# A change to a kernel

A Trainium2 kernel in raw Bass. Each change is traced through the code before it is run; then its result is given, and at the end why.

## The inputs

From the reference program:

~~~python
kernel_name = 'mk_xattn_ffn_d4_seqx_r4_b090d6'
~~~

The reference program's inputs, by name, type and shape:

~~~text
x: float32 [2, 1024, 256]
ctx_1024: float32 [2, 77, 256]
fside_Bx16xSxS2_0: float32 [2, 16, 1024, 77]
mask_Bx1xS2_ik0: int32 [2, 1, 77]
mask_Bx1xSxS2_bf0: bool [2, 1, 1024, 77]
L0_xattn_Wq: float32 [1024, 256]
L0_xattn_bq: float32 [1024]
L0_xattn_Wk: float32 [1024, 256]
L0_xattn_bk: float32 [1024]
L0_xattn_Wv: float32 [1024, 256]
L0_xattn_bv: float32 [1024]
L0_xattn_Wo: float32 [256, 1024]
L0_xattn_bo: float32 [256]
L0_ffn_W_in: float32 [256, 1024]
L0_ffn_b_in: float32 [1024]
L0_ffn_W_out: float32 [1024, 256]
L0_ffn_b_out: float32 [256]
L1_xattn_Wq: float32 [256, 256]
L1_xattn_Wk: float32 [256, 256]
L1_xattn_Wv: float32 [256, 256]
L1_xattn_Wo: float32 [256, 256]
L1_xattn_W1: float32 [1024, 256]
L1_xattn_b1: float32 [1024]
L1_xattn_W2: float32 [256, 1024]
L1_xattn_b2: float32 [256]
L1_xattn_g1: float32 [256]
L1_xattn_be1: float32 [256]
L1_xattn_g2: float32 [256]
L1_xattn_be2: float32 [256]
L1_ffn_ln1_g: float32 [256]
L1_ffn_ln1_b: float32 [256]
L1_ffn_w_qkv: float32 [256, 768]
L1_ffn_b_qkv: float32 [768]
L1_ffn_w_o: float32 [256, 256]
L1_ffn_b_o: float32 [256]
L1_ffn_ln2_g: float32 [256]
L1_ffn_ln2_b: float32 [256]
L1_ffn_gate_w: float32 [256, 8]
L1_ffn_gate_b: float32 [8]
L1_ffn_W1: float32 [8, 256, 1024]
L1_ffn_b1: float32 [8, 1024]
L1_ffn_W2: float32 [8, 1024, 256]
L1_ffn_b2: float32 [8, 256]
L2_ffn_Wg: float32 [256, 8]
L2_ffn_bg: float32 [8]
L2_ffn_W1: float32 [8, 256, 1024]
L2_ffn_b1: float32 [8, 1024]
L2_ffn_W2: float32 [8, 1024, 256]
L2_ffn_b2: float32 [8, 256]
L3_xattn_wq: float32 [256, 256]
L3_xattn_bq: float32 [256]
L3_xattn_wk: float32 [256, 256]
L3_xattn_bk: float32 [256]
L3_xattn_wv: float32 [256, 256]
L3_xattn_bv: float32 [256]
L3_xattn_wo: float32 [256, 256]
L3_xattn_bo: float32 [256]
L3_ffn_Wr: float32 [256, 8]
L3_ffn_br: float32 [8]
L3_ffn_W1: float32 [8, 256, 1024]
L3_ffn_W2: float32 [8, 1024, 256]
~~~

## The kernel

This version passes the check below. Parts that the changes do not touch are left out, as marked.

~~~python
from contextlib import ExitStack, nullcontext
import concourse.bass as bass
from concourse import mybir
ALU = mybir.AluOpType
ACT = mybir.ActivationFunctionType
F32 = mybir.dt.float32
BF16 = mybir.dt.bfloat16
I32 = mybir.dt.int32
U8 = mybir.dt.uint8
AX = mybir.AxisListType.X
P = 128
BATCH, SEQ, D = 2, 1024, 256
TOK = BATCH * SEQ
NT = TOK // P
KD = D // P
KEYS = 77
MAIN = 64
REST = KEYS - MAIN
HEADS, DK = 16, 16
# ... lines 20 to 22 left out
CH = 512
NCH = TOK // CH
ROW = D + EXPERTS
PLACES = (EXPERTS * NT + 2) * P
RING = 4
# ... lines 28 to 32 left out
class Core:
    def __init__(self, nc, ctx, dram):
        self.nc, self.dram = nc, dram
        sb = lambda name, shape, dt=F32: ctx.enter_context(nc.sbuf_tensor(name, shape, dt))
        self.x = sb("x_resid", [P, NT, D])
        self.rows = sb("x_norm", [P, NT, ROW])
# ... lines 39 to 41 left out
        self.ident = sb("ident", [P, P])
        self.ps = ctx.enter_context(nc.psum_tensor("banks", [P, 8, CH], F32))
# ... lines 44 to 47 left out
    def semaphore(self, ctx, name):
# ... lines 49 to 60 left out
    core.inputs_in = core.lasting_semaphore("inputs_in")
# ... lines 62 to 64 left out
class Loads:
    def __init__(self, core, ctx, name):
        self.core, self.ctx, self.name = core, ctx, name
        self.arrived, self.total = core.lasting_semaphore(f"{name}_in"), 0
        self.at = {}
    def place(self, n, shape, dt=F32):
        self.at[n] = self.ctx.enter_context(self.core.nc.sbuf_tensor(f"{self.name}_{n}", shape, dt))
# ... lines 72 to 74 left out
    def load(self, n, shape, source, dt=F32):
        self.at[n] = self.ctx.enter_context(self.core.nc.sbuf_tensor(f"{self.name}_{n}", shape, dt))
# ... lines 77 to 87 left out
def layer_norm(core, name, src, dst, dstT=None, affineT=None, gain=None, shift=None, first=False, fetch=None):
    nc = core.nc
    with ExitStack() as ctx:
        sb = lambda n, shape, dt=F32: ctx.enter_context(nc.sbuf_tensor(f"{name}_{n}", shape, dt))
        sem = lambda n: core.semaphore(ctx, f"{name}_{n}")
# ... lines 93 to 215 left out
        sb = lambda n, shape, dt=F32: ctx.enter_context(core.nc.sbuf_tensor(f"qw_{n}", shape, dt))
# ... lines 217 to 230 left out
def query_softmax_attention(core, w, quant):
    nc, dram, ps = core.nc, core.dram, core.ps
    W = BATCH * KEYS
    SCALE = 64 ** -0.5
    with ExitStack() as ctx:
        sb = lambda n, shape, dt=F32: ctx.enter_context(nc.sbuf_tensor(f"a0_{n}", shape, dt))
        sem = lambda n: core.semaphore(ctx, f"a0_{n}")
# ... lines 238 to 244 left out
        mx, tmp, nb = sb("mx", [KEYS, BATCH]), sb("tmp", [KEYS, BATCH]), sb("nb", [KEYS, BATCH])
        sums, rs = sb("sums", [KEYS, BATCH]), sb("rs", [KEYS, BATCH])
        kv_mm, k_sb, v_sb, g_mm, g_sb = sem("kv_mm"), sem("k_sb"), sem("v_sb"), sem("g_mm"), sem("g_sb")
        s_mm, chain, bias_ready, exp_done, v_ready, y_mm, y_sb = (
            sem("s_mm"), sem("chain"), sem("bias"), sem("exp"), sem("v"), sem("y_mm"), sem("y_sb"))
        w_in_whole, wT_mm, wT_sb = sem("w_in_whole"), sem("wT_mm"), sem("wT_sb")
        block = core.stage(ctx)
        @block.tensor
        def _(pe):
            for i, (part, wt) in enumerate(((w.keys, wkT), (w.values, wvT))):
# ... lines 255 to 259 left out
                mm.then_inc(kv_mm, 1)
# ... lines 261 to 271 left out
            pe.wait_ge(v_sb, FB // 2)
# ... lines 273 to 279 left out
            for b in range(BATCH):
                if b:
                    pe.wait_ge(wT_sb, b)
                for f in range(FB):
                    mm = pe.transpose(ps[:, 6 + f // 4, (f % 4) * P:(f % 4 + 1) * P], quant.w_inT[:, f, b * P:(b + 1) * P], core.ident[:])
# ... lines 285 to 289 left out
                mm.then_inc(s_mm, 1)
            pe.wait_ge(wT_sb, KD)
            for b in range(BATCH):
                pe.wait_ge(exp_done, b + 1)
                pe.wait_ge(v_ready, b + 1)
                for t in range(NT // BATCH):
                    n = b * 8 + t
                    if n >= 4:
                        pe.wait_ge(y_sb, n - 3)
                    pe.matmul(ps[:, 4 + n % 4, 0:D], ET[:, b, t * P:(t + 1) * P], vo[:, b, :], start=True, stop=True).then_inc(y_mm, 1)
        @block.scalar
        def _(act):
            w.keys.wait(act)
            act.wait_ge(kv_mm, 1)
# ... lines 304 to 308 left out
            act.wait_ge(kv_mm, 2)
            for f in range(FB):
                ins = act.activation(vT[:, f, :], ps[:, 4 + f // 2, (f % 2) * W:(f % 2 + 1) * W], ACT.Identity, bias=bv[:, f:f + 1])
                if f % 2:
                    ins.then_inc(v_sb, 1)
            act.wait_ge(g_mm, 1)
            act.copy(gT[:], ps[:, 0:KD, 0:W]).then_inc(g_sb, 1)
            act.wait_ge(g_mm, 2)
            act.copy(cT[:], ps[0:KEYS, 2:4, 0]).then_inc(g_sb, 1)
            for k in range(KD):
                act.wait_ge(wT_mm, k + 1)
                act.copy(quant.w_in[:, k, :].rearrange("p (c n) -> p c n", n=CH), ps[:, 6:8, :]).then_inc(wT_sb, 1)
            for b in range(BATCH):
                act.wait_ge(bias_ready, b + 1)
                act.activation(ET[:, b, :], ps[0:KEYS, 2 * b:2 * b + 2, :], ACT.Exp, bias=nb[:, b:b + 1], scale=SCALE,
                               accum_out=sums[:, b:b + 1]).then_inc(exp_done, 1)
        @block.vector
        def _(dve):
            count = [0]
            def link(ins):
                count[0] += 1
                ins.then_inc(chain, 1)
                dve.wait_ge(chain, count[0])
            def weight_scales(i, wt):
                half = slice(i * FB, (i + 1) * FB)
                link(dve.tensor_reduce(quant.amax[:, half], wt[:], AX, ALU.max, apply_absolute_value=True))
                link(dve.tensor_scalar(quant.amax[:, half], quant.amax[:, half], 1e-8, None, ALU.max))
                link(dve.reciprocal(quant.scale[:, half], quant.amax[:, half]))
# ... lines 337 to 354 left out
            link(dve.tensor_tensor(core.x[:], core.x[:], bo[:].unsqueeze(1).broadcast_to([P, NT, D]), ALU.add))
# ... lines 356 to 358 left out
            for b in range(BATCH):
                col = slice(b, b + 1)
                dve.wait_ge(s_mm, b + 1)
                link(dve.tensor_reduce(mx[:, col], ps[0:KEYS, 2 * b:2 * b + 2, :], mybir.AxisListType.XY, ALU.max))
                link(dve.tensor_scalar(tmp[:, col], mx[:, col], cT[:, col], -1.0, ALU.add, ALU.mult))
                link(dve.tensor_scalar(tmp[:, col], tmp[:, col], cT[:, col], None, ALU.add))
                dve.tensor_scalar(nb[:, col], tmp[:, col], SCALE, None, ALU.mult).then_inc(bias_ready, 1)
            for b in range(BATCH):
                dve.wait_ge(exp_done, b + 1)
                link(dve.reciprocal(rs[:, b:b + 1], sums[:, b:b + 1]))
                dve.tensor_scalar(vo[:, b, :], vo[:, b, :], rs[:, b:b + 1], None, ALU.mult).then_inc(v_ready, 1)
            for n in range(NT):
                dve.wait_ge(y_mm, n + 1)
                dve.tensor_tensor(core.x[:, n, :], core.x[:, n, :], ps[:, 4 + n % 4, 0:D], ALU.add).then_inc(y_sb, 1)
def quantised_ffn(core, quant):
    nc, dram, ps = core.nc, core.dram, core.ps
    x, xn, xnT = core.x, core.xn, core.xnT
    with ExitStack() as ctx:
        sb = lambda n, shape, dt=F32: ctx.enter_context(nc.sbuf_tensor(f"q_{n}", shape, dt))
        sem = lambda n: core.semaphore(ctx, f"q_{n}")
# ... lines 379 to 387 left out
        stats_done, moments_done, std_done, rstd_done, tile_normed = sem("stats"), sem("moments"), sem("std"), sem("rstd"), sem("normed")
        chain, xT_mm, xT_sb, xmax_done, xred, scales_done, xq_done = (
            sem("chain"), sem("xT_mm"), sem("xT_sb"), sem("xmax"), sem("xred"), sem("scales"), sem("xq"))
        h_mm, h_sb, hred, hmax_done, hq_done, bias_done, y_mm, y_sb = (
            sem("h_mm"), sem("h_sb"), sem("hred"), sem("hmax"), sem("hq"), sem("bias"), sem("y_mm"), sem("y_sb"))
        block = core.stage(ctx)
        @block.gpsimd
        def _(pool):
# ... lines 396 to 398 left out
            pool.tensor_tensor(x[:], x[:], quant.b_out[:].unsqueeze(1).broadcast_to([P, NT, D]), ALU.add).then_inc(bias_done, 1)
# ... lines 400 to 402 left out
        def _(dve):
            count = [0]
            def link(ins):
                count[0] += 1
                ins.then_inc(chain, 1)
                dve.wait_ge(chain, count[0])
            def scales_of(s, top):
                link(dve.tensor_scalar(s[:, 0:1], s[:, 0:1], 1e-8, None, ALU.max))
                link(dve.reciprocal(s[:, 1:2], s[:, 0:1]))
# ... lines 412 to 421 left out
            def hidden_maxima(c):
                for f in range(FB):
                    n = c * FB + f
                    dve.wait_ge(h_sb, n + 1)
                    dve.tensor_reduce(hmaxes[:, n:n + 1], hid[:, f, c * CH:(c + 1) * CH], AX, ALU.max, apply_absolute_value=True).then_inc(hmax_done, 1)
# ... lines 427 to 438 left out
            dve.reciprocal(rstd[:], std[:]).then_inc(rstd_done, 1)
# ... lines 440 to 447 left out
            dve.tensor_reduce(xmax[:], xmaxes[:], AX, ALU.max).then_inc(xmax_done, 1)
# ... lines 449 to 458 left out
            dve.tensor_reduce(hmax[:], hmaxes[:], AX, ALU.max).then_inc(hmax_done, 1)
# ... lines 460 to 464 left out
            for t in range(NT):
                if t + 4 < NT:
                    round_hidden(t + 4)
                dve.wait_ge(y_mm, t + 1)
                dve.scalar_tensor_tensor(x[:, t, :], ps[:, 4 + t % 4, 0:D], hs[:, 3:4], x[:, t, :], ALU.mult, ALU.add).then_inc(y_sb, 1)
        @block.tensor
        def _(pe):
            for g in range(NCH):
                pe.wait_ge(tile_normed, 4 * g + 4)
                for k in range(KD):
                    for j in range(4):
                        mm = pe.transpose(ps[:, 2 * g + k, j * P:(j + 1) * P], xn[:, 4 * g + j, k * P:(k + 1) * P], core.ident[:])
# ... lines 477 to 489 left out
            for t in range(NT):
                pe.wait_ge(hq_done, t + 1)
                if t >= 4:
                    pe.wait_ge(y_sb, t - 3)
                for f in range(FB):
                    mm = pe.matmul(ps[:, 4 + t % 4, 0:D], hid[:, f, t * P:(t + 1) * P], quant.w_out[:, f, :], start=(f == 0), stop=(f == FB - 1))
                mm.then_inc(y_mm, 1)
        @block.scalar
        def _(act):
            act.wait_ge(moments_done, NT + 1)
            act.activation(std[:], moments[:, :, 1], ACT.Sqrt).then_inc(std_done, 1)
            for g in range(NCH):
                for k in range(KD):
                    act.wait_ge(xT_mm, KD * g + k + 1)
                    act.copy(xnT[:, k, g * CH:(g + 1) * CH], ps[:, 2 * g + k, :]).then_inc(xT_sb, 1)
# ... lines 505 to 510 left out
def load_headed_cross_attention(core, ctx, name, wqT, wkT, wvT, woT, mask=None, bq=None, bk=None, bv=None):
    loads = Loads(core, ctx, name)
    for n, a in (("wk", wkT), ("wv", wvT), ("wq", wqT), ("wo", woT)):
        loads.load(n, [P, KD, D], a.rearrange("(k p) d -> p k d", p=P))
    loads.load("head_of", [P, 8], core.dram["head_of"])
    loads.load("rest_of", [8 * REST, 8], core.dram["rest_of"])
    if bq is not None:
        loads.load("bq", [P, KD], bq)
        loads.load("bk", [P, KD], bk)
        loads.load("bv", [P, D], bcast(bv, P))
    if mask is not None:
        loads.load("mask", [P, NT, KEYS], mask.rearrange("(t p) k -> p t k", p=P), U8)
    return loads
def headed_cross_attention(core, name, w, out, bias=None):
    nc, dram, ps = core.nc, core.dram, core.ps
    W = BATCH * KEYS
    HW = 4 * KEYS
    QUADS, QROWS = 4, 2 * DK
    with ExitStack() as ctx:
        sb = lambda n, shape, dt=F32: ctx.enter_context(nc.sbuf_tensor(f"{name}_{n}", shape, dt))
        sem = lambda n: core.semaphore(ctx, f"{name}_{n}")
        head_of, quarter_of = w["head_of"], sb("quarter_of", [P, 2])
# ... lines 533 to 546 stand in the diff
            mt, bt = w["mask"], sb("bt", [P, NT, KEYS])
        projection_bias = "bq" in w.at
# ... lines 549 to 558 stand in the diff
            w.wait(sp)
            if bias is not None:
                for t in range(NT):
                    if t >= 3:
                        sp.wait_ge(s_sb, t - 2)
                    sp.dma_start(bt[:, t % 3, :, :], bias[t]).then_inc(bias_in[t % 3], 16)
        @block.gpsimd
        def _(pool):
            by_batch = core.ctxT[:].rearrange("p k (b n) -> p k b n", b=BATCH)
# ... lines 568 to 582 stand in the diff
            def link(ins):
                count[0] += 1
                ins.then_inc(chain, 1)
                dve.wait_ge(chain, count[0])
            w.wait(dve)
            if bias is None:
                link(dve.tensor_scalar(bt[:], mt[:], -3e38, 3e38, ALU.mult, ALU.add))
                link(dve.scalar_tensor_tensor(bt[:], mt[:], NEG, bt[:], ALU.mult, ALU.add))
            link(dve.tensor_reduce(quarter_of[:], head_of[:].rearrange("p (j h) -> p h j", h=2), AX, ALU.max))
            link(dve.tensor_scalar(quarter_of[:], quarter_of[:], DK ** -0.5, None, ALU.mult))
            dve.wait_ge(kv_mm, 1)
            for k in range(KD):
                keys = ps[:, k, 0:W].rearrange("p (b n) -> p b n", b=BATCH)
                for h in range(2):
                    if projection_bias:
                        dve.tensor_scalar(kbd[:, :, k, h, :], keys, bkT[:, k:k + 1], quarter_of[:, h:h + 1], ALU.add, ALU.mult).then_inc(kbd_done, 1)
# ... lines 599 to 623 stand in the diff
                dve.wait_ge(s_mm, t + 1)
                if t >= 2:
                    dve.wait_ge(exp_done, t - 1)
                if bias is not None:
                    dve.wait_ge(bias_in[t % 3], 16 * (t // 3 + 1))
                    by_quad = lambda v: v.rearrange("p (k r h) n -> p r k (h n)", k=KD, r=QUADS)
                    ins = dve.tensor_tensor(by_quad(s[:, i, :, :]), ps[:, 0:QUADS, 0:HW].rearrange("p r (k c) -> p r k c", k=KD),
                                            by_quad(bt[:, t % 3, :, :]), ALU.add)
                else:
                    for k in range(KD):
                        half = s[:, i, 8 * k:8 * k + 8, :].rearrange("p (r h) n -> p r h n", r=QUADS)
# ... lines 635 to 661 stand in the diff
            add_projection(NT - 1)
        @block.scalar
        def _(act):
            w.wait(act)
            for n in range(KD * NCH):
                act.wait_ge(q_mm, n + 1)
                out_, in_ = qT[:, n // NCH, (n % NCH) * CH:(n % NCH + 1) * CH], ps[:, 4 + n % 4, :]
                if projection_bias:
                    act.activation(out_, in_, ACT.Identity, bias=bqT[:, n // NCH:n // NCH + 1]).then_inc(q_sb, 1)
                else:
                    act.copy(out_, in_).then_inc(q_sb, 1)
            def exponential(t):
# ... lines 674 to 688 stand in the diff
                    act.wait_ge(pT_mm, 3 * t + q + 1)
# ... lines 690 to 700 stand in the diff
            for k2 in range(KD):
                for k in range(KD):
                    mm = pe.matmul(ps[:, k2, 0:W], w["wk"][:, k, k2 * P:(k2 + 1) * P], core.ctxT[:, k, :], start=(k == 0), stop=(k == KD - 1))
            mm.then_inc(kv_mm, 1)
            pe.wait_ge(ctx_done, 2 * KD)
            for b in range(BATCH):
                for k in range(KD):
                    pe.matmul(ps[:, 2 + b, 0:D], ctx_main[:, k, b].rearrange("p h n -> p (h n)"), w["wv"][:, k, :],
                              start=(k == 0), stop=(k == KD - 1))
                for k in range(KD):
                    mm = pe.matmul(ps[0:8 * REST, 2 + b, D:2 * D], ctx_rest[:, k, b].rearrange("p h n -> p (h n)"), w["wv"][:, k, :],
                                   start=(k == 0), stop=(k == KD - 1))
            mm.then_inc(kv_mm, 1)
            for n in range(KD * NCH):
                k2, c = n // NCH, n % NCH
                if n >= 4:
                    pe.wait_ge(q_sb, n - 3)
                for k in range(KD):
                    mm = pe.matmul(ps[:, 4 + n % 4, :], w["wq"][:, k, k2 * P:(k2 + 1) * P], core.xnT[:, k, c * CH:(c + 1) * CH],
                                   start=(k == 0), stop=(k == KD - 1))
                mm.then_inc(q_mm, 1)
            pe.wait_ge(q_sb, KD * NCH)
            pe.wait_ge(kbd_done, 2 * KD)
            pe.wait_ge(v_sb, 1)
            def scores(t):
                if t:
                    pe.wait_ge(s_sb, t)
                for k in range(KD):
                    for r in range(QUADS):
                        rows = slice(r * QROWS, (r + 1) * QROWS)
# ... lines 731 to 745 stand in the diff
            scores(0)
# ... lines 747 to 752 stand in the diff
                    if n >= 2:
# ... lines 754 to 782 stand in the diff
    loads.load("ctx", [KEYS, BATCH, D], core.dram["ctx"].rearrange("b k d -> k b d"))
    loads.load("mask", [P, BATCH, KEYS], bcast(core.dram["mask_ik"], P), I32)
    return loads
def plain_cross_attention(core, inputs):
    nc, dram, ps = core.nc, core.dram, core.ps
    with ExitStack() as ctx:
        sb = lambda n, shape, dt=F32: ctx.enter_context(nc.sbuf_tensor(f"a2_{n}", shape, dt))
        sem = lambda n: core.semaphore(ctx, f"a2_{n}")
        ctx_sb, mi = inputs["ctx"], inputs["mask"]
        mf = sb("mf", [P, BATCH, KEYS])
        s, p = sb("s", [P, NT, KEYS]), sb("p", [P, NT, KEYS])
        mx, sums, rs = sb("mx", [P, NT]), sb("sums", [P, NT]), sb("rs", [P, NT])
        pT = sb("pT", [KEYS, NT, P])
        s_mm, chain, s_ready, exp_done, rs_done, pT_mm, pT_sb, y_mm, y_sb = (
            sem(x) for x in ("s_mm", "chain", "s_ready", "exp", "rs", "pT_mm", "pT_sb", "y_mm", "y_sb"))
        block = core.stage(ctx)
        PER = 4
        @block.sync
# ... lines 801 to 803 left out
        def _(pe):
            for t in range(NT):
# ... lines 806 to 808 left out
                if t % PER == PER - 1:
                    mm.then_inc(s_mm, 1)
            inputs.wait(pe)
            pe.wait_ge(exp_done, NT)
            for g in range(NT // 4):
                for j in range(4):
                    mm = pe.transpose(ps[0:KEYS, 4 + g, j * P:(j + 1) * P], p[:, 4 * g + j, :], core.ident[:])
                mm.then_inc(pT_mm, 1)
            for t in range(NT):
                pe.wait_ge(pT_sb, t // 4 + 1)
                if t >= 4:
                    pe.wait_ge(y_sb, t - 3)
                pe.matmul(ps[:, t % 4, 0:D], pT[:, t, :], ctx_sb[:, t // 8, :], start=True, stop=True).then_inc(y_mm, 1)
        @block.scalar
        def _(act):
            for t in range(NT):
                act.wait_ge(s_ready, t // 8 + 1)
                act.activation(p[:, t, :], s[:, t, :], ACT.Exp, accum_out=sums[:, t:t + 1]).then_inc(exp_done, 1)
            for g in range(NT // 4):
                act.wait_ge(pT_mm, g + 1)
                act.copy(pT[:, 4 * g:4 * g + 4, :], ps[0:KEYS, 4 + g, :].rearrange("p (t n) -> p t n", n=P)).then_inc(pT_sb, 1)
        @block.vector
        def _(dve):
            count = [0]
            def link(ins):
                count[0] += 1
                ins.then_inc(chain, 1)
                dve.wait_ge(chain, count[0])
            inputs.wait(dve)
            link(dve.tensor_scalar(mf[:], mi[:], NEG, None, ALU.mult))
            for b in range(BATCH):
                dve.wait_ge(s_mm, 2 * b + 2)
                sb_ = s[:, 8 * b:8 * b + 8, :]
                for c in range(2):
                    link(dve.scalar_tensor_tensor(s[:, 8 * b + 4 * c:8 * b + 4 * c + 4, :],
                                                  ps[:, 2 * b + c, 0:PER * KEYS].rearrange("p (t k) -> p t k", k=KEYS),
                                                  D ** -0.5, mf[:, b, :].unsqueeze(1).broadcast_to([P, 4, KEYS]), ALU.mult, ALU.add))
                link(dve.tensor_reduce(mx[:, 8 * b:8 * b + 8], sb_, AX, ALU.max))
                dve.tensor_tensor(sb_, sb_, mx[:, 8 * b:8 * b + 8].unsqueeze(2).broadcast_to([P, 8, KEYS]), ALU.subtract).then_inc(s_ready, 1)
            dve.wait_ge(exp_done, NT)
            link(dve.reciprocal(rs[:], sums[:]))
            for t in range(NT):
                dve.wait_ge(y_mm, t + 1)
                dve.scalar_tensor_tensor(core.x[:, t, :], ps[:, t % 4, 0:D], rs[:, t:t + 1], core.x[:, t, :],
                                         ALU.mult, ALU.add).then_inc(y_sb, 1)
def load_feed_forward(core, ctx, name, w1, b1, w2):
# ... lines 855 to 857 left out
    loads.load("w2", [P, FB, D], w2.rearrange("(f p) d -> p f d", p=P))
    return loads
def feed_forward(core, name, w, func, acc):
    nc, ps = core.nc, core.ps
    with ExitStack() as ctx:
        sem = lambda n: core.semaphore(ctx, f"{name}_{n}")
        hid = ctx.enter_context(nc.sbuf_tensor(f"{name}_hid", [P, 2, FB, CH], F32))
        h_mm, h_sb, y_mm, y_sb = sem("h_mm"), sem("h_sb"), sem("y_mm"), sem("y_sb")
# ... lines 866 to 868 left out
        def _(pe):
# ... lines 870 to 879 left out
            def second(c):
                pe.wait_ge(h_sb, (c + 1) * FB)
                for j in range(YB):
                    if c:
                        pe.wait_ge(y_sb, (c - 1) * YB + j + 1)
                    for f in range(FB):
                        mm = pe.matmul(ps[:, HB + j, 0:D], hid[:, c % 2, f, j * P:(j + 1) * P], w["w2"][:, f, :],
                                       start=(f == 0), stop=(f == FB - 1))
                    mm.then_inc(y_mm, 1)
# ... lines 889 to 894 left out
        def _(act):
            w.wait(act)
            for c in range(NCH):
                if c >= 2:
                    act.wait_ge(y_mm, (c - 1) * YB)
# ... lines 900 to 903 left out
        def _(dve):
            for t in range(NT):
                dve.wait_ge(y_mm, t + 1)
                dve.tensor_tensor(acc[:, t, :], acc[:, t, :], ps[:, HB + t % YB, 0:D], ALU.add).then_inc(y_sb, 1)
def routed_layer(core, name, kind, src, stream, func, gate_w, gate_b, w1, b1, w2, b2=None, affine=None, last=False):
    nc, dram, ps = core.nc, core.dram, core.ps
# ... lines 910 to 915 left out
    W = NT if local else S
    COLS = G * W if local else W
    with ExitStack() as ctx:
        sb = lambda n, shape, dt=F32: ctx.enter_context(nc.sbuf_tensor(f"{name}_{n}", shape, dt))
        sem = lambda n: core.semaphore(ctx, f"{name}_{n}")
        w1_sb, w2_sb = sb("w1", [P, EXPERTS, KD, FF]), sb("w2", [P, EXPERTS, FB, D])
# ... lines 922 to 924 left out
        if affine is not None:
            g_sb, s_sb = sb("gain", [P, KD]), sb("shift", [P, KD])
# ... lines 927 to 939 left out
        rows, rowsT = sb("rows", [P, RING, ROW]), sb("rowsT", [P, 2, KD, P])
# ... lines 941 to 943 left out
        early = rows[:].rearrange("p v d -> p (v d)")
# ... lines 945 to 948 left out
        before = y[:, 0, 0:P]
# ... lines 950 to 953 left out
        w8 = core.rows[:, :, D:D + EXPERTS]
# ... lines 955 to 961 left out
        past = rows[0:1].rearrange("p v d -> p (v d)")[:, 0:(S + 2) * (EXPERTS - 1)].rearrange("p (s e) -> p s e", e=EXPERTS - 1)
        w1_tile = xnT[:].rearrange("p u (k f) -> p u k f", k=KD)
        stats_done, moments_done, std_done, rstd_done, tile_normed = sem("stats"), sem("moments"), sem("std"), sem("rstd"), sem("normed")
        transposed, evac_act, evac_dve, added = sem("transposed"), sem("evac_act"), sem("evac_dve"), sem("added")
        params_in, stored, x_stored, pad_ready, made, x_in = (
            sem("params_in"), sem("stored"), sem("x_stored"), sem("pad_ready"), sem("made"), sem("x_in"))
        expert_in, experts_ready = [sem(f"expert_in{v}") for v in range(4)], sem("experts_ready")
        g_mm, chain, act_in, act_out, w_done, chosen_done, rank_mm = (
            sem("g_mm"), sem("chain"), sem("act_in"), sem("act_out"), sem("w"), sem("chosen"), sem("rank_mm"))
        b2_split, parts_done, lanes_done, table_mm, ids_done = (
            sem("b2_split"), sem("parts"), sem("lanes"), sem("table_mm"), sem("ids"))
        ids_in, ids_seen, tail_in, y_free, y_taken, acc_in = (
            sem("ids_in"), sem("ids_seen"), sem("tail"), sem("y_free"), sem("y_taken"), sem("acc_in"))
        rT_mm, rT_sb, h_mm, hT_sb, y_mm, y_sb, w1_in = (
            sem(n) for n in ("rT_mm", "rT_sb", "h_mm", "hT_sb", "y_mm", "y_sb", "w1_in"))
# ... lines 977 to 979 left out
        R_BANK, H_BANK, Y_BANK, RANK_BANK, TABLE_BANK = (0, 7), (1, 3), (5, 6), 5, 6
# ... lines 981 to 1002 left out
        def _(sp):
            for e in range(EXPERTS + 4):
# ... lines 1005 to 1007 left out
                if e < EXPERTS:
                    sp.dma_start(w1_sb[:, e, :, :], w1[e].rearrange("(k p) f -> p k f", p=P)).then_inc(expert_in[e % 4], 16)
                    sp.dma_start(w2_sb[:, e, :, :], w2[e].rearrange("(f p) d -> p f d", p=P)).then_inc(expert_in[e % 4], 16)
# ... lines 1011 to 1015 left out
        def _(pool):
# ... lines 1017 to 1021 left out
            pool.tensor_copy(ids[:, COLS:COLS + 3], pad_id[:].broadcast_to([P, 3])).then_inc(made, 1)
# ... lines 1023 to 1045 left out
            def gather(s, v):
                if local:
                    at = pool.value_load(column[0:1, bass.ds(s, 1)], min_val=0, max_val=COLS + 1)
                else:
                    at = s
                pool.tensor_copy(row_ids[:, v:v + 1], ids[:, bass.ds(at, 1)]).then_inc(ids_in, 1)
# ... lines 1052 to 1055 left out
            def add_rows(s, u, v, i, last_pair):
# ... lines 1057 to 1060 left out
                pool.wait_ge(y_sb, s + 3)
# ... lines 1062 to 1067 left out
            for s in range(3):
                with (pool.If(last_pair > 0) if s == 2 else nullcontext()):
                    at = pool.value_load(column[0:1, s:s + 1], min_val=0, max_val=COLS + 1) if local else s
# ... lines 1071 to 1080 left out
        def _(pe):
# ... lines 1082 to 1105 left out
            for g in range(G):
                pe.wait_ge(lanes_done, g + 1)
                for t in range(NT):
                    at = ps[:, TABLE_BANK, g * 2 * W:(g + 1) * 2 * W] if local else ps[:, TABLE_BANK, 0:2 * W]
# ... lines 1110 to 1165 left out
            def link(ins):
                count[0] += 1
                ins.then_inc(chain, 1)
                dve.wait_ge(chain, count[0])
# ... lines 1170 to 1388 left out
def self_attention(core, w, acc):
    nc, dram, ps = core.nc, core.dram, core.ps
    KT = SEQ // P
    NP = BATCH * HEADS // 2
    with ExitStack() as ctx:
        sb = lambda n, shape, dt=F32: ctx.enter_context(nc.sbuf_tensor(f"sa_{n}", shape, dt))
        sem = lambda n: core.semaphore(ctx, f"sa_{n}")
        parts = dram["scratch_parts"]
        parts_d = nc.dram_tensor("scratch_key_steps", (PARTS, D, BATCH * CH), BF16).ap()
        maxima = dram["scratch_max"]
        vh = sb("vh", [P, NT, HEADS, DK + 1])
        on = sb("on", [P, NT, D])
        with ExitStack() as c2:
# ... lines 1402 to 1407 left out
            mm_done, high_done, rest_done, middle_done, split, stored, v_mm, v_sb, ones = (
                sem2("mm"), sem2("high"), sem2("rest"), sem2("middle"), sem2("split"), [sem2("stored0"), sem2("stored1")],
# ... lines 1410 to 1495 left out
            def _(dve):
                def rest(n):
# ... lines 1498 to 1542 left out
        with ExitStack() as c3:
            sb3 = lambda n, shape, dt=F32: c3.enter_context(nc.sbuf_tensor(f"sh_{n}", shape, dt))
# ... lines 1545 to 1552 left out
            pT = sb3("pT", [P, 4, 2, CH])
            oT_sb_, rs = sb3("oT", [P, CH]), sb3("rs", [P, 4, 4])
# ... lines 1555 to 1557 left out
            a_mm, a_max, chain, m_split, mT_mm, mT_sb, b_mm, exp_done, pv_mm, oT_done, on_mm, on_done = (
# ... lines 1559 to 1597 left out
            def _(sp):
                def load_stack(s):
                    b, hp, u = s // (HEADS // 2), s % (HEADS // 2), s % U
                    rows = lambda w_, i: parts[w_, i, hp * 2 * DK:(hp + 1) * 2 * DK, b * SEQ:(b + 1) * SEQ].rearrange("(h p) n -> p h n", p=DK)
# ... lines 1602 to 1727 left out
                def link(ins):
                    count[0] += 1
                    ins.then_inc(chain, 1)
                    dve.wait_ge(chain, count[0])
# ... lines 1732 to 1790 left out
def token_projection(core, name, w, b, acc):
    nc, ps = core.nc, core.ps
    with ExitStack() as ctx:
        w_sb = ctx.enter_context(nc.sbuf_tensor(f"{name}_w", [P, KD, D], F32))
        b_sb = ctx.enter_context(nc.sbuf_tensor(f"{name}_b", [P, D], F32))
        loaded, bias_done, y_mm, y_sb = (core.semaphore(ctx, f"{name}_{n}") for n in ("loaded", "bias", "y_mm", "y_sb"))
# ... lines 1797 to 1819 left out
def add_to(core, name, dst, src, row=None):
    nc = core.nc
    with ExitStack() as ctx:
# ... lines 1823 to 1826 left out
        loaded = core.semaphore(ctx, f"{name}_loaded")
# ... lines 1828 to 1838 left out
def store_output(core):
    nc = core.nc
    with ExitStack() as ctx:
        stored = core.semaphore(ctx, "out_stored")
# ... lines 1843 to 1847 left out
def program(nc, dram, stages=range(1, 9)):
    with ExitStack() as ctx:
        core = Core(nc, ctx, dram)
# ... lines 1851 to 1863 left out
        if 3 in stages:
# ... lines 1865 to 1868 left out
            with ExitStack() as layer:
                affineT = load_affine(core, layer, "a3n", dram["L1_g1"], dram["L1_be1"])
                inputs = load_feed_forward(core, layer, "f1", dram["L1_W1T"], dram["L1_b1"], dram["L1_W2T"])
                with nc.sbuf_tensor("l1_h", [P, NT, D], F32) as h:
# ... lines 1873 to 1877 left out
        if 4 in stages:
            with ExitStack() as layer:
# ... lines 1880 to 1882 left out
                with nc.sbuf_tensor("l1f_h", [P, NT, D], F32) as h:
# ... lines 1884 to 1961 left out
def scratch(nc, dram):
# ... lines 1963 to 1965 left out
    dram["scratch_max"] = nc.dram_tensor("scratch_max", (PARTS, BATCH * HEADS // 2, 2, SEQ), BF16).ap()
# ... lines 1967 to 1978 left out
~~~

## The check

Each version is built for the chip and then run in the instruction-level simulator with its race detector on. The run must end, and the outputs must be finite and agree with the reference within bounds. A version can fail by a data race, a semaphore race, a deadlock, NaN or inf, wrong values, a read of memory that it has not written, or a refusal by the build. The simulator fills memory that was never written with NaN and refuses most reads of bytes that still belong to an earlier tile.

## Change 1, to the kernel above

~~~diff
--- before.py
+++ after.py
@@ -533,14 +533,16 @@
         qT = sb("qT", [P, KD, TOK])
         kbd = sb("kbd", [P, BATCH, KD, 2, KEYS])
         ctx_main, ctx_rest = sb("ctx_main", [P, KD, BATCH, 2, MAIN]), sb("ctx_rest", [P, KD, BATCH, 8, REST])
-        v_main, v_rest = sb("v_main", [P, BATCH, 8, 2, DK + 1]), sb("v_rest", [8 * REST, BATCH, 3, 8, DK + 1])
-        REST_AT = (0, 2)
+        v_main, v_rest = sb("v_main", [P, BATCH, 8, 2, DK]), sb("v_rest", [8 * REST, BATCH, 2, 8, DK])
         rest_of = w["rest_of"]
         s = sb("s", [P, 2, HEADS, KEYS])
         mx = sb("mx", [P, 2, HEADS])
-        e = sb("e", [P, 2, HEADS * KEYS])
+        WIDE = 80
+        e, halves = sb("e", [P, 2, HEADS, WIDE]), sb("halves", [P, 2, HEADS, WIDE // 2])
+        halved, rT_sb, rsT = sem("halved"), sem("rT_sb"), sb("rsT", [P, 2, KD * P])
         pT = sb("pT", [P, 2, 10, P])
-        rs, on, oT = sb("rs", [P, 2, HEADS]), sb("on", [P, 2, D]), sb("oT", [P, 2, KD, P])
+        sums, rs, oT = sb("sums", [P, 2, HEADS]), sb("rs", [P, 2, HEADS, DK]), sb("oT", [P, 2, KD, P])
+        rs_one, rs_wide = sb("rs_one", [P, 2, HEADS]), sem("rs_wide")
         if bias is not None:
             bt = sb("bt", [P, 3, HEADS, KEYS])
         else:
@@ -549,10 +551,10 @@
         if projection_bias:
             bqT, bkT, bv_bc = w["bq"], w["bk"], w["bv"]
         bias_in = [sem(f"bias{i}") for i in range(3)]
-        q_mm, q_sb, kv_mm, kbd_done, v_sb, ones_done, ctx_done = (
-            sem("q_mm"), sem("q_sb"), sem("kv_mm"), sem("kbd"), sem("v_sb"), sem("ones"), sem("ctx"))
-        s_mm, s_sb, chain, max_done, s_ready, exp_done, pT_mm, pT_sb, o_mm, o_sb, oT_mm, oT_sb, y_mm, y_sb = (
-            sem(x) for x in ("s_mm", "s_sb", "chain", "max", "s_ready", "exp", "pT_mm", "pT_sb", "o_mm", "o_sb", "oT_mm", "oT_sb", "y_mm", "y_sb"))
+        q_mm, q_sb, kv_mm, kbd_done, v_sb, zeros_done, ctx_done = (
+            sem("q_mm"), sem("q_sb"), sem("kv_mm"), sem("kbd"), sem("v_sb"), sem("zeros"), sem("ctx"))
+        s_mm, s_sb, chain, max_done, s_ready, exp_done, pT_mm, pT_sb, sums_done, rs_done, rT_mm, o_mm, oT_sb, y_mm, y_sb = (
+            sem(x) for x in ("s_mm", "s_sb", "chain", "max", "s_ready", "exp", "pT_mm", "pT_sb", "sums", "rs", "rT_mm", "o_mm", "oT_sb", "y_mm", "y_sb"))
         block = core.stage(ctx)
         @block.sync
         def _(sp):
@@ -568,15 +570,26 @@
             for k in range(KD):
                 pool.tensor_copy(ctx_main[:, k], by_batch[:, k, :, 0:MAIN].unsqueeze(2).broadcast_to([P, BATCH, 2, MAIN])).then_inc(ctx_done, 1)
                 pool.tensor_copy(ctx_rest[:, k], by_batch[:, k, :, MAIN:KEYS].unsqueeze(2).broadcast_to([P, BATCH, 8, REST])).then_inc(ctx_done, 1)
-            pool.memset(v_rest[:, :, 1], 0.0).then_inc(ones_done, 1)
-            pool.memset(v_main[:], 0.0).then_inc(ones_done, 1)
-            pool.wait_ge(ones_done, 2)
-            for h in range(2):
-                pool.memset(v_main[h * MAIN:(h + 1) * MAIN, :, :, h, DK:DK + 1], 1.0).then_inc(ones_done, 1)
-            for t in range(NT):
+            pool.memset(v_main[:], 0.0).then_inc(zeros_done, 1)
+            pool.memset(e[:, :, :, KEYS:WIDE], 0.0).then_inc(zeros_done, 1)
+            pool.wait_ge(zeros_done, 2)
+            def below_maximum(t):
                 pool.wait_ge(max_done, t + 1)
                 own = s[:, t % 2, :, :]
                 pool.tensor_tensor(own, own, mx[:, t % 2, :].unsqueeze(2).broadcast_to([P, HEADS, KEYS]), ALU.subtract).then_inc(s_ready, 1)
+            def row_sums(t):
+                pool.wait_ge(exp_done, t + 1)
+                if t >= 2:
+                    pool.wait_ge(sums_done, t - 1)
+                h, w2, w4 = halves[:, t % 2], WIDE // 2, WIDE // 4
+                pool.tensor_tensor(h, e[:, t % 2, :, 0:w2], e[:, t % 2, :, w2:WIDE], ALU.add).then_inc(halved, 1)
+                pool.wait_ge(halved, 2 * t + 1)
+                pool.tensor_tensor(h[:, :, 0:w4], h[:, :, 0:w4], h[:, :, w4:w2], ALU.add).then_inc(halved, 1)
+            below_maximum(0)
+            for t in range(NT):
+                if t + 1 < NT:
+                    below_maximum(t + 1)
+                row_sums(t)
         @block.vector
         def _(dve):
             count = [0]
@@ -599,25 +612,24 @@
                     else:
                         dve.tensor_scalar(kbd[:, :, k, h, :], keys, quarter_of[:, h:h + 1], None, ALU.mult).then_inc(kbd_done, 1)
             dve.wait_ge(kv_mm, 2)
-            dve.wait_ge(ones_done, 4)
+            dve.wait_ge(zeros_done, 2)
             for b in range(BATCH):
                 for h in range(2):
                     rows = slice(h * MAIN, (h + 1) * MAIN)
                     v = ps[rows, 2 + b, 0:D].rearrange("p (j h d) -> p j h d", h=2, d=DK)[:, :, h, :]
                     if projection_bias:
-                        link(dve.tensor_tensor(v_main[rows, b, :, h, 0:DK], v,
+                        link(dve.tensor_tensor(v_main[rows, b, :, h, :], v,
                                                bv_bc[rows].rearrange("p (j h d) -> p j h d", h=2, d=DK)[:, :, h, :], ALU.add))
                     else:
-                        link(dve.tensor_copy(v_main[rows, b, :, h, 0:DK], v))
+                        link(dve.tensor_copy(v_main[rows, b, :, h, :], v))
                 v = ps[0:8 * REST, 2 + b, D:2 * D].rearrange("p (g h d) -> p g h d", g=2, d=DK)
                 for g in range(2):
-                    own = v_rest[:, b, REST_AT[g], :, 0:DK]
+                    own = v_rest[:, b, g]
                     if projection_bias:
                         link(dve.tensor_tensor(own, v[:, g], bv_bc[0:8 * REST].rearrange("p (g h d) -> p g h d", g=2, d=DK)[:, g], ALU.add))
                     else:
                         link(dve.tensor_copy(own, v[:, g]))
                     link(dve.tensor_tensor(own, own, rest_of[:].unsqueeze(2).broadcast_to([8 * REST, 8, DK]), ALU.mult))
-                    link(dve.tensor_copy(v_rest[:, b, REST_AT[g], :, DK], rest_of[:]))
             dve.sem_inc(v_sb, 1)
             def scores(t):
                 i = t % 2
@@ -635,27 +647,39 @@
                         raw = ps[:, 0:QUADS, k * 2 * KEYS:(k + 1) * 2 * KEYS].rearrange("p r (h n) -> p r h n", h=2)
                         ins = dve.tensor_tensor(half, raw, bt[:, t, :].unsqueeze(1).unsqueeze(1).broadcast_to([P, QUADS, 2, KEYS]), ALU.min)
                 ins.then_inc(s_sb, 1)
+            def maxima(t):
                 dve.wait_ge(s_sb, t + 1)
-                dve.tensor_reduce(mx[:, i, :], s[:, i, :, :], AX, ALU.max).then_inc(max_done, 1)
+                dve.tensor_reduce(mx[:, t % 2, :], s[:, t % 2, :, :], AX, ALU.max).then_inc(max_done, 1)
+            def reciprocals(t):
+                dve.wait_ge(halved, 2 * t + 2)
+                dve.tensor_reduce(sums[:, t % 2, :], halves[:, t % 2, :, 0:WIDE // 4], AX, ALU.add).then_inc(sums_done, 1)
+                dve.wait_ge(sums_done, t + 1)
+                if t >= 2:
+                    dve.wait_ge(rT_mm, t - 1)
+                dve.reciprocal(rs_one[:, t % 2, :], sums[:, t % 2, :]).then_inc(rs_done, 1)
+                dve.wait_ge(rs_done, t + 1)
+                dve.tensor_copy(rs[:, t % 2], rs_one[:, t % 2, :].unsqueeze(2).broadcast_to([P, HEADS, DK])).then_inc(rs_wide, 1)
             def normalise(t):
-                i = t % 2
                 dve.wait_ge(o_mm, t + 1)
-                o = ps[:, 6, 0:HEADS * (DK + 1)].rearrange("p (h d) -> p h d", d=DK + 1)
-                link(dve.reciprocal(rs[:, i, :], o[:, :, DK]))
+                dve.wait_ge(rT_sb, t + 1)
                 if t >= 2:
-                    dve.wait_ge(oT_mm, t - 1)
-                dve.tensor_tensor(on[:, i, :].rearrange("p (h d) -> p h d", d=DK), o[:, :, 0:DK],
-                                  rs[:, i, :].unsqueeze(2).broadcast_to([P, HEADS, DK]), ALU.mult).then_inc(o_sb, 1)
+                    dve.wait_ge(y_mm, t - 1)
+                dve.tensor_tensor(oT[:, t % 2].rearrange("p k n -> p (k n)"), ps[:, 6, 0:KD * P], rsT[:, t % 2, :], ALU.mult).then_inc(oT_sb, 1)
             def add_projection(t):
                 dve.wait_ge(y_mm, t + 1)
                 dve.tensor_tensor(out[:, t, :], out[:, t, :], ps[:, 7, 0:D], ALU.add).then_inc(y_sb, 1)
             scores(0)
+            maxima(0)
             scores(1)
+            maxima(1)
             for t in range(NT):
                 if t:
                     normalise(t - 1)
                 if t + 2 < NT:
                     scores(t + 2)
+                reciprocals(t)
+                if t + 2 < NT:
+                    maxima(t + 2)
                 if t:
                     add_projection(t - 1)
             normalise(NT - 1)
@@ -674,15 +698,17 @@
                 act.wait_ge(s_ready, t + 1)
                 if t >= 2:
                     act.wait_ge(pT_mm, 3 * (t - 1))
-                main = e[:, t % 2, 0:HEADS * MAIN].rearrange("p (h k) -> p h k", k=MAIN)
-                rest = e[:, t % 2, HEADS * MAIN:HEADS * KEYS].rearrange("p (h k) -> p h k", k=REST)
-                act.activation(main, s[:, t % 2, :, 0:MAIN], ACT.Exp)
-                act.activation(rest, s[:, t % 2, :, MAIN:KEYS], ACT.Exp).then_inc(exp_done, 1)
-            def heads_transposed(t):
-                act.wait_ge(oT_mm, t + 1)
-                act.copy(oT[:, t % 2, :, :], ps[:, 7, D:2 * D].rearrange("p (k n) -> p k n", n=P)).then_inc(oT_sb, 1)
+                    act.wait_ge(halved, 2 * (t - 1))
+                act.activation(e[:, t % 2, :, 0:KEYS], s[:, t % 2, :, :], ACT.Exp).then_inc(exp_done, 1)
+            def reciprocals_turned(t):
+                act.wait_ge(rT_mm, t + 1)
+                if t >= 2:
+                    act.wait_ge(oT_sb, t - 1)
+                act.copy(rsT[:, t % 2, :], ps[:, 7, D:2 * D]).then_inc(rT_sb, 1)
             exponential(0)
             for t in range(NT):
+                if t:
+                    reciprocals_turned(t - 1)
                 if t >= 2:
                     act.wait_ge(o_mm, t - 1)
                 for q in range(3):
@@ -690,11 +716,9 @@
                     rows, blocks, at = (P, 4, 4 * (q - 1)) if q else (8 * REST, 2, 8)
                     act.copy(pT[0:rows, t % 2, at:at + blocks, :],
                              ps[0:rows, 4 + (3 * t + q) % 2, 0:blocks * P].rearrange("p (h n) -> p h n", n=P)).then_inc(pT_sb, 1)
-                if t:
-                    heads_transposed(t - 1)
                 if t + 1 < NT:
                     exponential(t + 1)
-            heads_transposed(NT - 1)
+            reciprocals_turned(NT - 1)
         @block.tensor
         def _(pe):
             w.wait(pe)
@@ -731,15 +755,17 @@
                         mm = pe.matmul(ps[:, r, k * 2 * KEYS:(k + 1) * 2 * KEYS], qT[rows, k, t * P:(t + 1) * P],
                                        kbd[rows, t // 8, k].rearrange("p h n -> p (h n)"), start=True, stop=True)
                 mm.then_inc(s_mm, 1)
-            def transpose_heads(t):
-                pe.wait_ge(o_sb, t + 1)
+            def turn_reciprocals(t):
+                pe.wait_ge(rs_wide, t + 1)
+                if t:
+                    pe.wait_ge(rT_sb, t)
+                for g in range(KD):
+                    mm = pe.transpose(ps[:, 7, D + g * P:D + (g + 1) * P], rs[:, t % 2, 8 * g:8 * g + 8, :].rearrange("p h d -> p (h d)"), core.ident[:])
+                mm.then_inc(rT_mm, 1)
+            def project(t):
+                pe.wait_ge(oT_sb, t + 1)
                 if t:
                     pe.wait_ge(y_sb, t)
-                for k in range(KD):
-                    mm = pe.transpose(ps[:, 7, D + k * P:D + (k + 1) * P], on[:, t % 2, k * P:(k + 1) * P], core.ident[:])
-                mm.then_inc(oT_mm, 1)
-            def project(t):
-                pe.wait_ge(oT_sb, t + 1)
                 for k in range(KD):
                     mm = pe.matmul(ps[:, 7, 0:D], oT[:, t % 2, k, :], w["wo"][:, k, :], start=(k == 0), stop=(k == KD - 1))
                 mm.then_inc(y_mm, 1)
@@ -747,6 +773,10 @@
             scores(1)
             for t in range(NT):
                 i = t % 2
+                if t:
+                    turn_reciprocals(t - 1)
+                if t + 2 < NT:
+                    scores(t + 2)
                 pe.wait_ge(exp_done, t + 1)
                 for q in range(3):
                     n = 3 * t + q
@@ -754,29 +784,27 @@
                         pe.wait_ge(pT_sb, n - 1)
                     for j in range(4 if q else 2):
                         if q:
-                            rows, at = P, (4 * (q - 1) + j) * P
+                            rows, block_of = P, e[:, i, 8 * (q - 1) + 2 * j:8 * (q - 1) + 2 * j + 2, 0:MAIN]
                         else:
-                            rows, at = 8 * REST, HEADS * MAIN + j * 8 * REST
-                        mm = pe.transpose(ps[0:rows, 4 + n % 2, j * P:(j + 1) * P], e[:, i, at:at + rows], core.ident[:])
+                            rows, block_of = 8 * REST, e[:, i, 8 * j:8 * j + 8, MAIN:KEYS]
+                        mm = pe.transpose(ps[0:rows, 4 + n % 2, j * P:(j + 1) * P], block_of, core.ident[:])
                     mm.then_inc(pT_mm, 1)
-                if t:
-                    transpose_heads(t - 1)
-                if t + 2 < NT:
-                    scores(t + 2)
                 if t:
                     project(t - 1)
                 pe.wait_ge(pT_sb, 3 * t + 1)
-                o, D1 = ps[:, 6, 0:HEADS * (DK + 1)], 8 * (DK + 1)
-                pe.matmul(o, pT[0:8 * REST, i, 8, :], v_rest[:, t // 8, 0:2].rearrange("p g h d -> p (g h d)"), start=True, stop=False)
-                pe.matmul(o[:, D1:2 * D1], pT[0:8 * REST, i, 9, :], v_rest[:, t // 8, 2].rearrange("p h d -> p (h d)"),
-                          start=False, stop=False)
+                if t:
+                    pe.wait_ge(oT_sb, t)
+                for g in range(KD):
+                    pe.matmul(ps[:, 6, g * P:(g + 1) * P], v_rest[:, t // 8, g].rearrange("p h d -> p (h d)"), pT[0:8 * REST, i, 8 + g, :],
+                              start=True, stop=False)
                 for j in range(8):
                     if j % 4 == 0:
                         pe.wait_ge(pT_sb, 3 * t + 2 + j // 4)
-                    mm = pe.matmul(o[:, j * D1 // 4:(j + 1) * D1 // 4], pT[:, i, j, :],
-                                   v_main[:, t // 8, j].rearrange("p h d -> p (h d)"), start=False, stop=(j == 7))
+                    g, q = j // 4, j % 4
+                    mm = pe.matmul(ps[q * QROWS:(q + 1) * QROWS, 6, g * P:(g + 1) * P], v_main[:, t // 8, j].rearrange("p h d -> p (h d)"),
+                                   pT[:, i, j, :], start=False, stop=True)
                 mm.then_inc(o_mm, 1)
-            transpose_heads(NT - 1)
+            turn_reciprocals(NT - 1)
             project(NT - 1)
 def load_plain_cross_attention(core, ctx):
     loads = Loads(core, ctx, "a2")
~~~

### Trace

1. Hunks in order.
   - Buffers: `v_main` and `v_rest` lose the ones column and the zero block. `e` becomes [P,2,16,80]; `halves`, `rsT`, `sums`, `rs_one` are new, `rs` widens to [.,16,16], `on` goes.
   - Semaphores: `zeros_done`, `sums_done`, `rs_done`, `rs_wide`, `rT_mm`, `rT_sb`, `halved` in; `ones_done`, `o_sb`, `oT_mm` out.
   - Pool: zeroes `v_main` and the pad of `e`; `row_sums` folds 80 to 40 to 20.
   - DVE: values copied without ones; `maxima`, `reciprocals` split out; `normalise` multiplies bank 6 by `rsT` into `oT`.
   - ACT: one exp per tile; `reciprocals_turned` copies bank 7, columns D:2D.
   - PE: `turn_reciprocals` writes bank 7 D:2D; the `y_sb` wait moves into `project`; block transposes read strided `e`; the output product is turned, with bank 6 as [P, 2 groups × 128].

2. Space. Per partition: `e` +384, `halves` +5120, `rsT` +2048, `rs` to 2048 (+1920), `sums` and `rs_one` +256, `on` -2048, `v_main` -128, `v_rest` 3264 to 2048 = -1216. The net is +6336 bytes. The allocations of `core.xnT` and `core.ctxT` are left out, so no total can be formed.

3. First use of the new bytes. Is the pad of `e` written before it is read? `pool.memset(e[:, :, :, KEYS:WIDE], 0.0)` is followed by `pool.wait_ge(zeros_done, 2)`. Exp writes 0:KEYS, disjoint from the pad. `v_main` zeros meet DVE writes after `dve.wait_ge(zeros_done, 2)`. `v_rest` is covered by g = 0, 1, full 8×16. Nothing is unwritten.

4. Row sums. Trip 0: first add takes `halved` to 1, the wait is 2*0+1; the second takes it to 2. DVE waits 2, reduces 20 columns, `sums_done` 1, then reciprocal, `rs_done` 1, then the wide copy. Trip 2: Pool waits `sums_done` 1 before reusing halves slot 0; ACT waits `halved` 2 and `pT_mm` 3 before rewriting `e` slot 0. Reuse of `rs` waits `rT_mm` t-1, `rsT` waits `oT_sb` t-1, `oT` waits `y_mm` t-1. Each reader has a wait.

5. Could the waits form a cycle? Trip 0: PE `scores(2)` needs `s_sb` 2, given by DVE `scores(1)` before its loop. DVE `scores(2)` needs `s_mm` 3 and `exp_done` 1; exp(0) needs `s_ready` 1 from `below_maximum(0)`. DVE `reciprocals(0)` needs `halved` 2, which Pool reaches after `below_maximum(1)`, fed by `maxima(1)`. Trip 1: PE `turn_reciprocals(0)` needs `rs_wide` 1; ACT then gives `rT_sb` 1; DVE `normalise(0)` needs `o_mm` 1 and that; `project(0)` follows. Middle trip 8: ACT exp(8), issued in its trip 7, needs `s_ready` 9; Pool issues that after `row_sums(6)`, and DVE `maxima(8)` after `reciprocals(6)`. Last: `turn_reciprocals(15)` needs `rs_wide` 16, from DVE trip 15; ACT's final `reciprocals_turned(15)` then serves `normalise(15)`. No cycle appears.

6. Operands. Main block: `e[:, i, 2 heads, 0:MAIN]`, 128 elements, step 80 between heads, output 128 rows. Rest block: 8×13 = 104 elements, output 104 rows. Partitions come from dim 0. Whether the builder accepts a two-level pattern in `transpose` is not printed. Matmul shapes: `v_rest` [104,128] with `pT` [104,128] gives [128,128]; `v_main[j]` [128,32] gives 32 rows at partition 32q. These start partitions are legal column tiles.

7. Layout. For j = 5: g = 1, q = 1, rows 32 to 63 of columns 128:256, heads 10 and 11. The rest matmul of g = 1 covers heads 8 to 15 in the same row order, and `rs` columns of group 1 turn into the same rows. The intended sum matches.

8. Does the accumulation in bank 6 hold? Tile 0 issues, in order:
   - g = 0: `v_rest` product, `start=True, stop=False`, columns 0:128, partitions 0:128.
   - g = 1: the same with `start=True`, columns 128:256, partitions 0:128.
   - j = 0..3: `start=False` into columns 0:128, quadrant q.
   - j = 4..7: `start=False` into columns 128:256.

   Both groups lie in one 2 KiB bank and in all four quadrants. The Trainium skill's PSUM page states that a matmul with the first flag clears written bits over the whole bank in the quadrants it writes, keeping the data, and that a later matmul without it overwrites where the bit is clear. After the g = 1 start, bits of columns 0:128 are clear. So j = 0 overwrites rows 0:32 of columns 0:128, and j = 1, 2, 3 do likewise for the other quadrants. Each (g, q) has just one main product, so nothing restores the rest term. Group 1 keeps its bits and accumulates properly.

9. Effect. Heads 0 to 7 lose the contribution of keys 64 to 76, 13 of 77. The denominator is still summed over all 77 through `halves`. By that page, the product in bank 6 stays finite but is short in half of the channels, in every tile. The removed code issued a single start over all 272 columns, with a zero block for the second half.

10. Does bank 6 have a read/write conflict? PE waits `oT_sb` t before rewriting it, and `normalise(t-1)` raises that after its read. Closed.

11. Bank 7. The old `transpose_heads(t)` waited `y_sb` t before writing D:2D; `turn_reciprocals(t)` waits only `rs_wide` t+1 and `rT_sb` t. DVE trip 1 runs `reciprocals(1)`, `maxima(3)`, then `add_projection(0)`, which reads bank 7 0:D. PE trip 2 `turn_reciprocals(1)` may write bank 7 from `rs_wide` 2 on, before `y_sb` 1. Nothing orders the two. The bytes are disjoint, yet the PSUM page calls for separation per bank and quadrant. Between `rs_wide` 2 and the read lies `maxima(3)`, a reduction of 1232 elements, so the short transposes may well finish before it; an overlap is possible rather than certain.

12. Weighing. Two faults remain. The cleared bits in bank 6 strike on every schedule, from tile 0. The bank 7 conflict depends on timing, or on a detector that treats disjoint bytes of a bank as conflicting. The certain one ranks first: finite but wrong output is the forecast, with a race report as the main alternative.

Verdict before the run: it gives wrong values (chance of passing: 4 in 100).

### Result

The version was refused by the build.

~~~text
AssertionError: matmul: the stationary operand (lhsT) lowers to [[2560, 128], [80, 8], [1, 13]], which must be a [K, M] pattern with exactly one free dimension (got 3 dims including the partition dim); slice or rearrange lhsT so its free dims merge (the compiler back end: "RHS AP can only have one free dimension")
  line 2004, in kernel: program(nc, dram)
  line 1896, in program: headed_cross_attention(core, "a1", inputs, xn, bias=dram["bias"])
  line 722, in headed_cross_attention: @block.tensor
  line 790, in _: mm = pe.transpose(ps[0:rows, 4 + n % 2, j * P:(j + 1) * P], block_of, core.ident[:])
~~~

## Trying a fix

The message concerns the first rest block at `q` = 0. In `[[2560, 128], [80, 8], [1, 13]]`, 2560 is one partition's 2*16*80 elements, 80 is `WIDE`, 8 the heads and 13 `REST`. Since 8 steps of 80 around runs of 13 cannot merge, two free dimensions remain. The change's padded `e` set this off; the main blocks, two runs of 64, would be refused too. A repair must make every block one contiguous run. Packing `e` again serves both; then Pool folds 64 columns to 32 and adds the 13 others, so no pad remains and `zeros_done` counts 1. Two faults behind it, from steps 8 and 11, are mended as well: each group in bank 6 finishes before the next start, and `turn_reciprocals` waits for `y_sb` again.

~~~diff
--- before.py
+++ after.py
@@ -538,6 +538,6 @@
         s = sb("s", [P, 2, HEADS, KEYS])
         mx = sb("mx", [P, 2, HEADS])
-        WIDE = 80
-        e, halves = sb("e", [P, 2, HEADS, WIDE]), sb("halves", [P, 2, HEADS, WIDE // 2])
+        WIDE = MAIN // 2
+        e, halves = sb("e", [P, 2, HEADS * KEYS]), sb("halves", [P, 2, HEADS, WIDE])
         halved, rT_sb, rsT = sem("halved"), sem("rT_sb"), sb("rsT", [P, 2, KD * P])
         pT = sb("pT", [P, 2, 10, P])
@@ -572,6 +572,4 @@
                 pool.tensor_copy(ctx_rest[:, k], by_batch[:, k, :, MAIN:KEYS].unsqueeze(2).broadcast_to([P, BATCH, 8, REST])).then_inc(ctx_done, 1)
             pool.memset(v_main[:], 0.0).then_inc(zeros_done, 1)
-            pool.memset(e[:, :, :, KEYS:WIDE], 0.0).then_inc(zeros_done, 1)
-            pool.wait_ge(zeros_done, 2)
             def below_maximum(t):
                 pool.wait_ge(max_done, t + 1)
@@ -582,8 +580,10 @@
                 if t >= 2:
                     pool.wait_ge(sums_done, t - 1)
-                h, w2, w4 = halves[:, t % 2], WIDE // 2, WIDE // 4
-                pool.tensor_tensor(h, e[:, t % 2, :, 0:w2], e[:, t % 2, :, w2:WIDE], ALU.add).then_inc(halved, 1)
+                h = halves[:, t % 2]
+                main = e[:, t % 2, 0:HEADS * MAIN].rearrange("p (h k) -> p h k", k=MAIN)
+                rest = e[:, t % 2, HEADS * MAIN:HEADS * KEYS].rearrange("p (h k) -> p h k", k=REST)
+                pool.tensor_tensor(h, main[:, :, 0:WIDE], main[:, :, WIDE:MAIN], ALU.add).then_inc(halved, 1)
                 pool.wait_ge(halved, 2 * t + 1)
-                pool.tensor_tensor(h[:, :, 0:w4], h[:, :, 0:w4], h[:, :, w4:w2], ALU.add).then_inc(halved, 1)
+                pool.tensor_tensor(h[:, :, 0:REST], h[:, :, 0:REST], rest, ALU.add).then_inc(halved, 1)
             below_maximum(0)
             for t in range(NT):
@@ -613,5 +613,5 @@
                         dve.tensor_scalar(kbd[:, :, k, h, :], keys, quarter_of[:, h:h + 1], None, ALU.mult).then_inc(kbd_done, 1)
             dve.wait_ge(kv_mm, 2)
-            dve.wait_ge(zeros_done, 2)
+            dve.wait_ge(zeros_done, 1)
             for b in range(BATCH):
                 for h in range(2):
@@ -653,5 +653,5 @@
             def reciprocals(t):
                 dve.wait_ge(halved, 2 * t + 2)
-                dve.tensor_reduce(sums[:, t % 2, :], halves[:, t % 2, :, 0:WIDE // 4], AX, ALU.add).then_inc(sums_done, 1)
+                dve.tensor_reduce(sums[:, t % 2, :], halves[:, t % 2, :, :], AX, ALU.add).then_inc(sums_done, 1)
                 dve.wait_ge(sums_done, t + 1)
                 if t >= 2:
@@ -700,5 +700,8 @@
                     act.wait_ge(pT_mm, 3 * (t - 1))
                     act.wait_ge(halved, 2 * (t - 1))
-                act.activation(e[:, t % 2, :, 0:KEYS], s[:, t % 2, :, :], ACT.Exp).then_inc(exp_done, 1)
+                main = e[:, t % 2, 0:HEADS * MAIN].rearrange("p (h k) -> p h k", k=MAIN)
+                rest = e[:, t % 2, HEADS * MAIN:HEADS * KEYS].rearrange("p (h k) -> p h k", k=REST)
+                act.activation(main, s[:, t % 2, :, 0:MAIN], ACT.Exp)
+                act.activation(rest, s[:, t % 2, :, MAIN:KEYS], ACT.Exp).then_inc(exp_done, 1)
             def reciprocals_turned(t):
                 act.wait_ge(rT_mm, t + 1)
@@ -760,4 +763,5 @@
                 if t:
                     pe.wait_ge(rT_sb, t)
+                    pe.wait_ge(y_sb, t)
                 for g in range(KD):
                     mm = pe.transpose(ps[:, 7, D + g * P:D + (g + 1) * P], rs[:, t % 2, 8 * g:8 * g + 8, :].rearrange("p h d -> p (h d)"), core.ident[:])
@@ -785,8 +789,8 @@
                     for j in range(4 if q else 2):
                         if q:
-                            rows, block_of = P, e[:, i, 8 * (q - 1) + 2 * j:8 * (q - 1) + 2 * j + 2, 0:MAIN]
+                            rows, at = P, (4 * (q - 1) + j) * P
                         else:
-                            rows, block_of = 8 * REST, e[:, i, 8 * j:8 * j + 8, MAIN:KEYS]
-                        mm = pe.transpose(ps[0:rows, 4 + n % 2, j * P:(j + 1) * P], block_of, core.ident[:])
+                            rows, at = 8 * REST, HEADS * MAIN + j * 8 * REST
+                        mm = pe.transpose(ps[0:rows, 4 + n % 2, j * P:(j + 1) * P], e[:, i, at:at + rows], core.ident[:])
                     mm.then_inc(pT_mm, 1)
                 if t:
@@ -795,11 +799,10 @@
                 if t:
                     pe.wait_ge(oT_sb, t)
-                for g in range(KD):
-                    pe.matmul(ps[:, 6, g * P:(g + 1) * P], v_rest[:, t // 8, g].rearrange("p h d -> p (h d)"), pT[0:8 * REST, i, 8 + g, :],
-                              start=True, stop=False)
                 for j in range(8):
-                    if j % 4 == 0:
-                        pe.wait_ge(pT_sb, 3 * t + 2 + j // 4)
                     g, q = j // 4, j % 4
+                    if q == 0:
+                        pe.matmul(ps[:, 6, g * P:(g + 1) * P], v_rest[:, t // 8, g].rearrange("p h d -> p (h d)"), pT[0:8 * REST, i, 8 + g, :],
+                                  start=True, stop=False)
+                        pe.wait_ge(pT_sb, 3 * t + 2 + g)
                     mm = pe.matmul(ps[q * QROWS:(q + 1) * QROWS, 6, g * P:(g + 1) * P], v_main[:, t // 8, j].rearrange("p h d -> p (h d)"),
                                    pT[:, i, j, :], start=False, stop=True)
~~~

Every block becomes 128 or 104 adjacent elements. `halved` still counts two per tile, so its waits hold. `e` and `halves` together shrink by 1408 bytes per partition. The added `y_sb` wait asks for `add_projection` of the preceding DVE trip, whose inputs PE has already issued, so no cycle forms. The start of group 1 clears only finished columns' bits. The main risk left is how the simulator takes the 32-row products that follow a 128-row start. Chance of passing: 75 in 100.

The patched version passed the check.

The pass confirms that flat blocks cure the refusal. The `y_sb` wait and the regrouping in bank 6 were not tested alone, nor on a chip. "A repair must make every block one contiguous run" is too strong: one free dimension of constant step meets the message. The patch gives up the single Exp and the padded fold; copying the blocks to a flat buffer before `transpose` might have kept both, but that was not run.

## Why change 1 failed

Outside the DoubleRow modes, the build takes a stationary operand only if its free dimensions merge into one, which here needs the outer step to equal the inner count times the inner step; the rule of one free dimension comes from the message. Before the change, all 64-key parts stood side by side in `e`, followed by all 13-key parts, so each slice `e[:, i, at:at + rows]` was already flat.

On a chip. The build refuses this version, so no program exists and nothing reaches a chip.

The trace in hindsight. Step 6 went wrong. It had the operand in hand, "128 elements, step 80 between heads", then left it with "Whether the builder accepts a two-level pattern in `transpose` is not printed", and step 12 dropped the question. The printed code gave a hint: the removed lines read a flat `e`, and the multi-level stationary operands that the change adds, such as `rs` and `v_main[:, t // 8, j]`, merge under `.rearrange("p h d -> p (h d)")`.

Step 8's fault was not run: by the Trainium skill's PSUM page, the second `start=True` in bank 6 clears the first group's bits. The patched version lacks it, since each group's `v_main` products follow its own `v_rest` start and finish before the next group's start. Step 11's bank 7 overlap was not run either; the patched version adds `pe.wait_ge(y_sb, t)` to `turn_reciprocals`. The byte sums of step 2 recount correctly to +6336.

To carry over. When a change alters the layout or the slicing of a buffer that feeds `transpose` or the stationary side of a matmul, write out each operand's [step, count] pairs and check that its free dimensions merge into one.
